# A change to a kernel

A Trainium2 kernel in raw Bass. Each change is traced through the code before it is run; then its result is given, and at the end why.

## The inputs

The reference program's inputs, by name, type and shape:

~~~text
L0_attn_x: float32 [4, 1024, 256]
L0_attn_Wqkvg: float32 [1024, 256]
L0_attn_bqkvg: float32 [1024]
L0_attn_wave_frequency: float32 [16]
L0_attn_wave_damping: float32 [16]
L0_attn_wave_phase: float32 [16]
L0_attn_field_coupling: float32 [16, 16]
L0_attn_Wout: float32 [256, 256]
L0_attn_bout: float32 [256]
L0_ffn_w_gate: float32 [704, 256]
L0_ffn_w_up: float32 [704, 256]
L0_ffn_w_down: float32 [256, 704]
L1_attn_w_qkv: float32 [256, 768]
L1_attn_w_out: float32 [256, 256]
L1_attn_b_out: float32 [256]
L1_ffn_Wr: float32 [256, 8]
L1_ffn_Wg: float32 [8, 256, 512]
L1_ffn_Wu: float32 [8, 256, 512]
L1_ffn_Wd: float32 [8, 512, 256]
L1_ffn_Sg: float32 [256, 512]
L1_ffn_Su: float32 [256, 512]
L1_ffn_Sd: float32 [512, 256]
~~~

## The kernel

This version passes the check below. Parts that the changes do not touch are left out, as marked.

~~~python
import concourse.bass as bass
from concourse import mybir
from contextlib import ExitStack
F32 = mybir.dt.float32
F32R = mybir.dt.float32r
BF16, F16 = mybir.dt.bfloat16, mybir.dt.float16
U32, U16 = mybir.dt.uint32, mybir.dt.uint16
ALU = mybir.AluOpType
ACT = mybir.ActivationFunctionType
AX = mybir.AxisListType
P = 128
B, N, D = 4, 1024, 256
# ... lines 13 to 16 left out
NCH = T // 512
# ... lines 18 to 41 left out
GROUPS = ((DIRECT, 8),) + tuple((i, min(i + 4, NE)) for i in range(8, NE, 4))
# ... lines 43 to 45 left out
AHEAD = 2
# ... lines 47 to 56 left out
XB, HB = 2 * D // BLK, 2 * FF // BLK
# ... lines 58 to 60 left out
def live(u, first, end):
    return not isinstance(u, int) or first <= u < end
def halves(c, h):
    return c // 2 * 3 + h if isinstance(c, int) else (c - h) + (c - h) // 2 + h
def build(nc, cst, xT, x, wqkvgT, wave_cols, bias_cols, coupling_rows, woutT, bout, wgu_rows, wd_rows, wqk_T, wo_rows, bo, wr, experts, out):
    ctx = ExitStack()
    with ctx:
# ... lines 68 to 193 left out
        inner = [nc.alloc_sbuf_tensor_at(f"inner{c}", [P, 4, CH], F32, offset=base + place["at"] - 8 * 1024 * (3 - c)) for c in range(AHEAD)]
# ... lines 195 to 322 left out
        def _(act):
# ... lines 324 to 371 left out
            for i, (table, turns) in enumerate(TABLES):
# ... lines 373 to 390 left out
            def normalise(b):
                act.wait_ge(rs_done, b + 1)
                for i in range(TB):
                    last_ = act.activation(X[:, b * TB + i], X[:, b * TB + i], ACT.Identity, scale=rstd[:, i:i + 1], bias=nmr[:, i:i + 1])
                last_.then_inc(ln_done, 1)
            for b in range(1, B):
                batch(b, (b - 1) % 2)
                if b > 1:
                    normalise(b - 2)
            wave(B - 1, (B - 1) % 2)
            normalise(B - 2)
# ... lines 402 to 419 left out
            normalise(B - 1)
# ... lines 421 to 433 left out
            def normalise(v, par):
                act.wait_ge(b_rs, v + 1)
                for i in range(2):
                    last_ = act.activation(X[:, 2 * v + i], X[:, 2 * v + i], ACT.Identity, scale=brs[:, par, i:i + 1], bias=bnm[:, par, i:i + 1])
                last_.then_inc(b_ln, 1)
            def step(u, par):
                if live(u, 3, NP + 3):
                    h_high(2 * u - 5, 1)
                if live(u, 4, NP + 4):
                    normalise(u - 4, par)
# ... lines 444 to 506 left out
            normalise(NP - 4, 0)
            h_size(NP - 1, 1)
            h_high(NT - 4, 0)
            fold_high()
            h_high(NT - 3, 1)
            normalise(NP - 3, 1)
            h_high(NT - 2, 0)
            y_high(0, 0)
            h_high(NT - 1, 1)
            x_high(1, 1)
            normalise(NP - 2, 0)
            act.preload_act_table(ACT.Exp)
            z_high(0, 0)
            normalise(NP - 1, 1)
            def rows_copied(c):
                act.wait_ge(d_rt, c + 1)
                wait(act, d_xlo, c - RX + 1)
                bank = c % 2 * 4
                act.activation(rx[:, c % RX], PS[:, bank:bank + 2], ACT.Copy).then_inc(d_rx, 1)
            def step_chunk(c, h):
                if live(c, 0, NCH):
                    exponentials(c, 0)
                if live(c, -2, NCH - 2):
                    x_high(c + 2, h)
                if live(c, 0, NCH):
                    exponentials(c, 1)
                if live(c, -1, NCH - 1):
                    y_high(c + 1, 1 - h)
                if live(c, 0, NCH):
                    p_high(c)
                if live(c, -1, NCH - 1):
                    z_high(c + 1, 1 - h)
                if isinstance(c, int) and c == NCH - 1:
                    rows_copied(0)
                    rows_copied(1)
                if isinstance(c, int) and c == NCH:
                    for n in range(2, 5):
                        rows_copied(n)
                if live(c, 1, NCH + 1):
                    normalise_chunk(c - 1, 1 - h)
            for c in range(2):
                step_chunk(c, c % 2)
            act.wait_ge(d_raw, 32)
            act.activation(hi_of[2], raw_of[2][:], ACT.Copy).then_inc(d_shi, 1)
            with act.Fori(1, B - 1) as b:
                for h in range(2):
                    step_chunk(2 * b + h, h)
            act.activation(SWh[:], shared_raw[:], ACT.Copy).then_inc(d_shi, 1)
            for c in range(NCH - 2, NCH + 1):
                step_chunk(c, c % 2)
            def x_high(n, h, rows):
                act.activation(DTh[:, h], rows, ACT.Copy).then_inc(d_xhi, 1)
            def x_high_late(n):
                act.wait_ge(d_lx, 16 * (n - AHEAD + 1))
                x_high(n, n % 2, late_rows[:])
            def load_rows(n):
                act.dma_start(late_rows[:], XTD[n]).then_inc(d_lx, 16)
            for n in range(AHEAD):
                x_high(n, n, rx[:, n])
            for c in range(5, NCH - 1):
                rows_copied(c)
            act.wait_ge(d_raw, 48)
            act.activation(hi_of[0], raw_of[0][:], ACT.Copy).then_inc(d_shi, 1)
            rows_copied(NCH - 1)
            act.wait_ge(d_max, 1)
            act.activation(sco[:], sco[:], ACT.Exp).then_inc(d_exp, 1)
            act.preload_act_table(ACT.Silu)
            act.wait_ge(xt_kept, 16 * (NCH - AHEAD))
            for n in range(4 * AHEAD):
                act.wait_ge(d_gu, n + 1)
                wait(act, d_hb, n - 1)
                act.activation(gs[:, n % 2], PS[:, 2 + 2 * (n % 2)], ACT.Silu).then_inc(d_si, 1)
            def normalise(c, first, end):
                act.wait_ge(d_rs, c + 1)
                for i in range(first, end):
                    last_ = act.activation(X[:, 4 * c + i], X[:, 4 * c + i], ACT.Identity, scale=rstd4[:, c, i:i + 1], bias=nmr4[:, c, i:i + 1])
                if end == 4 or c == NCH - 1:
                    last_.then_inc(d_ln, 1)
            def shared(c, chunks=((), (), (), ())):
                for j in range(4):
                    n = 4 * c + j
# ... lines 588 to 599 stand in the diff
                if c < NCH - 1:
                    x_high_late(c + 1)
            def x_high_e(i, h):
                act.wait_ge(e_t, i + 1)
                wait(act, e_gu, i - 1)
                act.activation(xeh[:, h].rearrange("p a c -> p (a c)"), PS[:, h, 0:D], ACT.Copy).then_inc(e_xhi, 1)
            def silu_e(i, h):
                act.wait_ge(e_gu, i + 1)
                wait(act, e_hb, i - 1)
                act.activation(gs[:, h], PS[:, 2], ACT.Silu).then_inc(e_si, 1)
            def h_high_e(i, h):
                act.wait_ge(e_ht, i + 1)
                wait(act, e_dn, i - 1)
                act.activation(heh[:, h].rearrange("p a c -> p (a c)"), PS[:, 4 + h], ACT.Copy).then_inc(e_hhi, 1)
            def rows(i, h):
                act.dma_start(xe[:, h], XS[bass.ds(i * P, P)]).then_inc(d_xe[h], 16)
            def tile(i, h, groups=None, first=False, final=False):
                if not first:
                    h_high_e(i - 1, 1 - h)
                silu_e(i, h)
                if not final:
                    x_high_e(i + 1, 1 - h)
                    if not isinstance(i, int) or DIRECT <= i + 3 < NE:
                        if groups is not None:
                            act.wait_ge(d_rows, 16 * groups)
                        rows(i + 3, 1 - h)
            x_high_e(0, 0)
            tile(0, 0, first=True)
            for i in range(1, 5):
                tile(i, i % 2, groups=1 if i == 3 else None)
            with act.Fori(0, NE // 4 - 2) as g:
                for i in range(5, 9):
                    tile(4 * g + i, i % 2, groups=g + 2 if i == 5 else None)
            act.wait_ge(d_rows, 16 * len(GROUPS))
            load_rows(AHEAD)
            for i in range(4 * (NE // 4) - 3, NE):
                tile(i, i % 2, final=i == NE - 1)
# ... lines 637 to 648 stand in the diff
            pool.memset(zrow[:], 0.0)
            def split_low(b, h):
                pool.wait_ge(x_hi, 2 * b + h + 1)
                pool.tensor_tensor(xl[:, h], xraw[:, h], xh[:, h].bitcast(F32), ALU.subtract).then_inc(x_lo, 1)
            split_low(0, 0)
            split_low(0, 1)
            pool.wait_ge(ld_c, 16)
            pool.wait_ge(dve_s, 2)
            pool.tensor_tensor(cpe[:], cpe[:], cs[:, 2].unsqueeze(2).to_broadcast([P, KD, HEADS]), ALU.mult)
            pool.drain()
            for m in range(KD):
                pool.tensor_tensor(QG[:, m, 1, CH:CH + D].rearrange("p (j d) -> p j d", d=HD),
                                   cpe[:, m].unsqueeze(2).to_broadcast([P, HEADS, HD]),
                                   C[:, C_CHAN:C_CHAN + HD].unsqueeze(1).to_broadcast([P, HEADS, HD]),
                                   ALU.mult).then_inc(mix_set, 1)
            def inverse_deviation(b):
                pool.wait_ge(mv_done, b + 1)
                wait(pool, ln_done, b)
                pool.tensor_tensor(rstd[:], mv[:, :, 1], C[:, C_EPS:C_EPS + TB], ALU.add)
                pool.tensor_tensor(nmr[:], zrow[:, 0:TB], mv[:, :, 0], ALU.subtract)
                pool.drain()
                pool.tensor_tensor(rstd[:], rstd[:], C[:, C_HALF:C_HALF + TB], ALU.pow)
                pool.drain()
                pool.tensor_tensor(nmr[:], nmr[:], rstd[:], ALU.mult).then_inc(rs_done, 1)
            split_low(1, 0)
            for m in range(KD):
                pool.wait_ge(act_s, 14 + m)
                pool.tensor_tensor(Wv[:, 0, m, 0:CH], Wv[:, 0, m, 0:CH], cosB[:, m], ALU.mult).then_inc(kernel_set, 1)
            split_low(1, 1)
            with pool.Fori(1, B - 1) as b:
                for h in range(2):
                    split_low(b + 1, h)
                inverse_deviation(b - 1)
            inverse_deviation(B - 2)
            def dequantise(dst, x_, s_, n, done):
                pool.tensor_tensor(dst.rearrange("p (b e) -> p b e", e=BLK), x_.rearrange("p (b e) -> p b e", e=BLK),
                                   s_.unsqueeze(2).to_broadcast([P, n // BLK, BLK]), ALU.mult).then_inc(done, 1)
            def x_grid(u, par):
                pool.wait_ge(xq_a, u + 1)
                wait(pool, xt, u)
                dequantise(bq[:], bx[:, par], qsc[:, par, 0:XB], 2 * D, xq_b)
            def dequantise_weights(g):
                pool.wait_ge(q_grid, g + 1)
                dequantise(wrow[:, g], wq1[g % 2][:], wsc[:, g % 2], 2 * FFP, wq_b)
            dequantise_weights(0)
            dequantise_weights(1)
            x_grid(0, 0)
            inverse_deviation(B - 1)
            pool.wait_ge(ln_done, B)
            pool.memset(hq[:, :, :, FF:], 0.0)
            def h_grid(v, par):
                pool.wait_ge(q_grid, v + 4)
                wait(pool, ht, 2 * v - 2)
                for i in range(2):
                    half = slice(i * FF, (i + 1) * FF)
                    dequantise(hq[:, par, i, 0:FF], hx[:, par, half],
                               qsc[:, 1 - par, XB + i * FF // BLK:XB + (i + 1) * FF // BLK], FF, hq_b)
            def deviation(v, par):
                pool.wait_ge(b_mv, v + 1)
                wait(pool, b_ln, v - 1)
                pool.tensor_tensor(brs[:, par], bmv[:, par, :, 1], C[:, C_EPS:C_EPS + 2], ALU.add)
                pool.tensor_tensor(bnm[:, par], zrow[:, 0:2], bmv[:, par, :, 0], ALU.subtract)
                pool.drain()
                pool.tensor_tensor(brs[:, par], brs[:, par], C[:, C_HALF:C_HALF + 2], ALU.pow)
                pool.drain()
                pool.tensor_tensor(bnm[:, par], bnm[:, par], brs[:, par], ALU.mult).then_inc(b_rs, 1)
            def step(u, par):
                if live(u, -1, NP - 2):
                    x_grid(u + 2, par)
                if live(u, 3, NP + 3):
                    deviation(u - 3, 1 - par)
                if live(u, 1, NP + 1):
                    h_grid(u - 1, 1 - par)
            step(-1, 1)
            dequantise_weights(2)
            for u in range(4):
                step(u, u % 2)
            with pool.Fori(2, NP // 2 - 1) as r:
                step(2 * r, 0)
                step(2 * r + 1, 1)
# ... lines 729 to 768 left out
                pool.tensor_tensor(lo, raw, hi.bitcast(F32), ALU.subtract).then_inc(w_ready, 1)
            def split_part(e, n):
                place_, half, cols = (e + 2) % SLOTS, n % 2, slice(n // 2 * 2 * D, (n // 2 + 1) * 2 * D)
                hi, lo, raw = (t[:, cols].rearrange("p (n d) -> p n d", d=D) for t in (hi_of[place_], lo_of[place_], raw_of[place_]))
                if half == 0:
                    pool.tensor_tensor(hi, raw, zrow[:, :].unsqueeze(1).to_broadcast([P, 2, D]), ALU.add).then_inc(high_part, 1)
                else:
                    pool.wait_ge(high_part, PARTS // 2 * (e - 2) + n // 2 + 1)
                    last_ = pool.tensor_tensor(lo, raw, hi.bitcast(F32), ALU.subtract)
                    if n == PARTS - 1:
                        last_.then_inc(w_ready, 1)
            def fetch(out_, i, done):
                pool.indirect_dma_start(out=out_, out_offset=None, in_=XD,
                                        in_offset=bass.IndirectOffsetOnAxis(ap=token_of[:, i:i + 1], axis=0)).then_inc(done, 16)
            def keep(g):
                first, end = GROUPS[g]
                pool.wait_ge(d_stage[g % 2], 16 * sum(GROUPS[n][1] - GROUPS[n][0] for n in range(g % 2, g + 1, 2)))
                wait(pool, d_rows, 16 * g)
                pool.dma_start(XS[first * P:end * P].rearrange("(n p) d -> p n d", p=P), stages[g % STAGES][:, 0:end - first]).then_inc(d_rows, 16)
            def gather_tokens(first, end, split=None, part=0, every_=2):
                for g in range(first, end):
                    if g >= STAGES:
                        pool.wait_ge(d_rows, 16 * (g - STAGES + 1))
                    for n, i in enumerate(range(*GROUPS[g])):
                        fetch(stages[g % STAGES][:, n], i, d_stage[g % 2])
                        if split is not None and n % every_ == every_ - 1:
                            split_part(split, part)
                            part += 1
                    if g > 0:
                        keep(g - 1)
            def load_expert(e):
                if e >= SLOTS:
                    used = pool.value_load(cum_tiles[0:1, e - SLOTS:e - SLOTS + 1], min_val=1, max_val=NE)
                    pool.wait_ge(e_dn, used)
                    pool.tensor_tensor(freed[:], zrow[:, 0:4], zrow[:, 0:4], ALU.add)
                pool.dma_start(raw_of[(e + 2) % SLOTS][:], experts[e]).then_inc(d_raw2, 16)
            def loaded(e):
                pool.wait_ge(d_raw2, 16 * (e - 1))
                split_expert(e)
            pool.wait_ge(x_kept, 16 * NCH)
            pool.wait_ge(d_token_of, 1)
            for i in range(DIRECT):
                if i >= 2:
                    pool.wait_ge((d_row0, d_row1)[i % 2], 16 * (i // 2))
                fetch(xe[:, i] if i < 2 else xd[:, i - 2], i, (d_row0, d_row1)[i % 2])
            load_expert(2)
            gather_tokens(0, 2)
            pool.wait_ge(d_dn, 2 * AHEAD)
            pool.wait_ge(d_raw2, 16)
            gather_tokens(2, 8, split=2)
            gather_tokens(8, 9)
            load_expert(3)
            gather_tokens(9, 10)
            pool.wait_ge(d_raw2, 16 * 2)
            gather_tokens(10, 12, split=3, every_=1)
            gather_tokens(12, 14, split=3, part=8)
            gather_tokens(14, len(GROUPS))
            load_expert(4)
            keep(len(GROUPS) - 1)
            loaded(4)
            for e in range(5, E):
                load_expert(e)
                loaded(e)
            def gather(c):
                for t in range(4):
                    for j in range(2):
                        pool.indirect_dma_start(out=gathered[c][:, j, t], out_offset=None, in_=YS,
                                                in_offset=bass.IndirectOffsetOnAxis(ap=pos[:, j, 4 * c + t:4 * c + t + 1], axis=0)
                                                ).then_inc(d_gr[c], 16)
                        pool.tensor_tensor(pause[:, 4 * c + t, j], zrow[:, 0:28], zrow[:, 0:28], ALU.add)
            def deviation4(n, first, end):
                pool.wait_ge(d_mv, end)
                chunks = slice(first, end)
                eps, half = (C[:, at:at + 4].unsqueeze(1).to_broadcast([P, end - first, 4]) for at in (C_EPS, C_HALF))
                zeros = zrow[:, 0:4].unsqueeze(1).to_broadcast([P, end - first, 4])
                pool.tensor_tensor(rstd4[:, chunks], mv4[:, chunks, :, 1], eps, ALU.add)
                pool.tensor_tensor(nmr4[:, chunks], zeros, mv4[:, chunks, :, 0], ALU.subtract).then_inc(p_dev, 1)
                pool.wait_ge(p_dev, 2 * n + 1)
                pool.tensor_tensor(rstd4[:, chunks], rstd4[:, chunks], half, ALU.pow).then_inc(p_dev, 1)
                pool.wait_ge(p_dev, 2 * n + 2)
# ... lines 849 to 860 stand in the diff
            dve.tensor_reduce(cs[:, 0], cpl[:], AX.X, ALU.max, negate=True).then_inc(dve_s, 1)
            dve.wait_ge(ld_wc, 32)
            dve.tensor_scalar(sm[:, 6], wc[:, 0], 0.15915494309189535, None, ALU.mult)
            dve.tensor_scalar(sm[:, 7], wc[:, 2], 0.15915494309189535, None, ALU.mult)
            dve.tensor_scalar(nbc[:], bc[:, 6:8], 0.5, None, ALU.mult)
            dve.memset(sm[:, 14], 0.25)
            dve.memset(sm[:, 15], 0.0)
            dve.drain()
            dve.tensor_scalar(sm[:, 4].bitcast(U32), sm[:, 6].bitcast(U32), 0xFFFFF000, None, ALU.bitwise_and)
            dve.tensor_scalar(sm[:, 13], sm[:, 7], ROUND, ROUND, ALU.add, ALU.subtract)
            dve.drain()
            dve.tensor_tensor(sm[:, 5], sm[:, 6], sm[:, 4], ALU.subtract)
            dve.tensor_tensor(sm[:, 17], sm[:, 7], sm[:, 13], ALU.subtract)
            dve.drain()
            dve.tensor_scalar(sm[:, 16], sm[:, 17], 0.25, None, ALU.add)
            dve.drain()
            for i in range(4):
                dve.tensor_scalar(sm[:, PHASE[i]], sm[:, 14 + i], TWO_PI, None, ALU.mult)
            for k in range(KD):
                dve.wait_ge(wq_hi, k + 1)
                dve.tensor_tensor(WQl[:, k], wraw[:, k], WQh[:, k].bitcast(F32), ALU.subtract).then_inc(wq_lo, 1)
            dve.wait_ge(act_s, 2)
            dve.reciprocal(cs[:, 2], cs[:, 1]).then_inc(dve_s, 1)
            dve.wait_ge(ld_c, 16)
            iota = C[:, C_IOTA:C_IOTA + CH]
            for m in range(KD):
                dve.tensor_scalar(F1[:, m], iota, sm[:, 4, m:m + 1], None, ALU.mult)
                dve.tensor_scalar(F2[:, m], iota, sm[:, 5, m:m + 1], None, ALU.mult)
            dve.drain()
            dve.tensor_scalar(S1[:], F1[:], ROUND, ROUND, ALU.add, ALU.subtract)
            dve.tensor_scalar(S2[:], F2[:], ROUND, ROUND, ALU.add, ALU.subtract)
            dve.drain()
            dve.tensor_tensor(F1[:], F1[:], S1[:], ALU.subtract)
            dve.tensor_tensor(F2[:], F2[:], S2[:], ALU.subtract)
            dve.drain()
            dve.tensor_tensor(Wv[:, 0, :, 0:CH], F1[:], F2[:], ALU.add)
            dve.drain()
            for i, (table, turns) in enumerate(TABLES):
                for m in range(KD):
                    dve.tensor_scalar(turns[:, m], Wv[:, 0, m, 0:CH], sm[:, 14 + i, m:m + 1], ROUND, ALU.add, ALU.add)
                dve.drain()
                dve.scalar_tensor_tensor(turns[:, 0:KD], turns[:, 0:KD], ROUND, Wv[:, 0, :, 0:CH], ALU.subtract, ALU.subtract).then_inc(turns_done, 1)
            dve.wait_ge(ld_wo, 32)
            dve.tensor_copy(onr[:], C[0:2, C_ONE:C_ONE + P])
            dve.tensor_copy(obr[:, 1], ob[:])
            dve.drain()
            dve.tensor_tensor(obr[:, 0], ob[:], obr[:, 1].bitcast(F32), ALU.subtract)
            dve.drain()
            dve.tensor_copy(obr[0:1, 0], ob[0:1, :]).then_inc(ob_rows, 1)
            def queries(c):
                for m in range(KD):
                    dve.wait_ge(act_q, KD * c + m + 1)
                    dve.scalar_tensor_tensor(qf[:, m], eq[:, m], 1.0, rq[:, m], ALU.min, ALU.add).then_inc(dve_a, 1)
            def keys(c):
                for m in range(KD):
                    dve.wait_ge(act_k, KD * c + m + 1)
                    dve.scalar_tensor_tensor(kf[:, m], ek[:, m], 1.0, rk[:, m], ALU.min, ALU.add).then_inc(dve_a, 1)
            def half(b, par, h):
                c = 2 * b + h
                tok = slice(h * CH, (h + 1) * CH)
                if h == 0:
                    queries(c)
                    keys(c)
                else:
                    keys(c)
                    queries(c)
                dve.drain()
                for m in range(KD):
                    dve.wait_ge(act_g, KD * c + m + 1)
                    dve.scalar_tensor_tensor(QG[:, m, par, tok], eg[:, m], 1.0, qf[:, m], ALU.add, ALU.mult).then_inc(dve_a, 1)
                for m in range(KD):
                    dve.wait_ge(proj, 8 * c + ORDER[h].index(6 + m) + 1)
                    if h == 0:
                        dve.scalar_tensor_tensor(DEP[:, m], PS[:, 6 + m], bc[:, 4 + m:5 + m], kf[:, m],
                                                 ALU.add, ALU.mult).then_inc(dve_v, 1)
                    else:
                        dve.scalar_tensor_tensor(kf[:, m], PS[:, 6 + m], bc[:, 4 + m:5 + m], kf[:, m],
                                                 ALU.add, ALU.mult, accum_out=dsum[:, m, 0:1]).then_inc(dve_v, 1)
                dve.drain()
            half(0, 0, 0)
# ... lines 941 to 1104 left out
            def step(u, par):
# ... lines 1106 to 1111 left out
                if has_x or has_h:
                    part = slice(0 if has_x else XB, XB + HB if has_h else XB)
                    scales(qsc[:, par, part], qinv[:, part])
# ... lines 1115 to 1256 left out
            for n in range(AHEAD):
# ... lines 1258 to 1278 left out
            for j, (oh, top) in enumerate(((oh1, rt[2]), (oh2, rt[3]))):
# ... lines 1280 to 1289 left out
                if j == 0:
                    dve.scalar_tensor_tensor(sco[:], oh[:], -2.0, sco[:], ALU.mult, ALU.add)
                    dve.wait_ge(xt_kept, 16 * (NCH - AHEAD))
# ... lines 1293 to 1325 left out
                              C[:, C_IOTA:C_IOTA + NE + 1].unsqueeze(2).to_broadcast([P, NE + 1, E]), ALU.is_le)
            hidden(1, 0)
            dve.drain()
            dve.tensor_scalar(r8[3][:], r8[3][:], float(P), None, ALU.mult)
            dve.tensor_reduce(past[:], bigt[:], AX.X, ALU.add)
            dve.drain()
            dve.tensor_tensor(slot[:], slot[:], every(r8[3][:]), ALU.add)
            dve.drain()
            for j, oh in enumerate((oh1, oh2)):
                dve.tensor_tensor(tmp[:], slot[:], oh[:], ALU.mult)
                dve.drain()
                dve.tensor_reduce(posf[:, :, j], tmp[:], AX.X, ALU.add)
                dve.drain()
            dve.tensor_copy(pos[:], posf[:].rearrange("p t j -> p j t"))
            dve.tensor_scalar(tilef[:], posf[:], 1.0 / P, 0.5 / P - 0.5, ALU.mult, ALU.add)
            hidden(1, 1)
            dve.drain()
            dve.tensor_scalar(tile_of[:].rearrange("p t j d -> p (t j) d"), twice(tilef[:]), ROUND, ROUND, ALU.add, ALU.subtract)
            dve.drain()
            dve.scalar_tensor_tensor(row_of[:].rearrange("p t j d -> p (t j) d"), tile_of[:].rearrange("p t j d -> p (t j) d"), -float(P),
                                     twice(posf[:]), ALU.mult, ALU.add)
            each_tile = in_tile[:].rearrange("p t j (n d) -> p (t j) n d", d=2)
            dve.tensor_tensor(each_tile, pairs(columns[:, 0:NE + 1], 2 * NT), doubled(tile_of[:], (NE + 1) // 2), ALU.is_equal)
            hidden(1, 2)
            dve.drain()
            dve.tensor_tensor(each_tile, each_tile, doubled(tokens[:].rearrange("p t (j d) -> p t j d", d=2), (NE + 1) // 2),
                              ALU.mult).then_inc(d_tile, 1)
            def added(c):
                for w in range(2):
                    dve.wait_ge(d_dn, 2 * c + w + 1)
                    rows = X[:, 4 * c + 2 * w:4 * c + 2 * w + 2]
                    src = PS[:, (4 if c == 1 else 6) + w].rearrange("p (t d) -> p t d", d=D)
                    dve.tensor_tensor(rows, src, rows, ALU.add).then_inc(d_add, 1)
            dve.wait_ge(x_kept, 16 * NCH)
            for q in range(4):
                dve.tensor_tensor(in_row[:, 8 * q:8 * q + 8].rearrange("p t j (n d) -> p (t j) n d", d=2), pairs(columns[:], 16),
                                  doubled(row_of[:, 8 * q:8 * q + 8], P // 2), ALU.is_equal).then_inc(d_row, 1)
                if q == 0:
                    hidden(1, 3)
            dve.tensor_scalar(past[:], past[:], float(E - 1), None, ALU.min)
            dve.drain()
            dve.tensor_scalar(third[:], past[:], 1.0 / SLOTS, 1.0 / SLOTS, ALU.mult, ALU.add)
            dve.drain()
            dve.tensor_scalar(third[:], third[:], ROUND, ROUND, ALU.add, ALU.subtract)
            dve.drain()
            dve.tensor_scalar(past[:], past[:], float(E + 1), 2.0 * E, ALU.mult, ALU.add)
            dve.drain()
            dve.scalar_tensor_tensor(of_tile[:], third[:], -float(SLOTS * E), past[:], ALU.mult, ALU.add)
            dve.wait_ge(d_table, 1)
            dve.tensor_scalar(token_of[:], PS[:, 0, 0:NE], float(TOKEN_0), None, ALU.add).then_inc(d_token_of, 1)
            added(0)
            def gated(c, part):
                if part == 0:
                    dve.wait_ge(d_gr[c], 16 * 8)
                dve.drain()
                for t in range(2 * (part % 2), 2 * (part % 2) + 2):
                    at = 4 * c + t
                    dve.scalar_tensor_tensor(X[:, at], gathered[c][:, part // 2, t], gate[:, part // 2, at:at + 1], X[:, at], ALU.mult, ALU.add)
            def statistics(c):
                h = c % 2 * 4
                dve.drain()
                for i in range(4):
                    dve.bn_stats(st6[:, h + i], X[:, 4 * c + i])
                dve.drain()
                for i in range(4):
                    last_ = dve.bn_aggr(mv4[:, c, i], st6[:, h + i])
                last_.then_inc(d_mv, 1)
            def shared(c, parts=((), (), (), ()), done=()):
                for j in range(4):
                    n = 4 * c + j
                    dve.wait_ge(d_si, n + 1)
                    wait(dve, d_hhi, n - 1 - 4 * AHEAD)
                    dve.tensor_tensor(hb[:, j % 2], PS[:, 3 + 2 * (j % 2)], gs[:, j % 2], ALU.mult).then_inc(d_hb, 1)
                    for piece in parts[j][:1]:
                        gated(*piece)
                    dve.wait_ge(d_hhi, n + 1 - 4 * AHEAD)
                    dve.tensor_tensor(Hl[:, j], hb[:, j % 2], Hh[:, j].bitcast(F32), ALU.subtract).then_inc(d_hlo, 1)
                    for piece in parts[j][1:]:
                        gated(*piece)
                if c < NCH - 1:
# ... lines 1406 to 1411 stand in the diff
                dve.tensor_tensor(xel[:, h].rearrange("p a c -> p (a c)"), PS[:, h, 0:D],
                                  xeh[:, h].rearrange("p a c -> p (a c)").bitcast(F32), ALU.subtract).then_inc(e_xlo, 1)
            def hidden_e(i, h):
                dve.wait_ge(e_si, i + 1)
                wait(dve, e_ht, i - 1)
                dve.tensor_tensor(hb[:, h], PS[:, 3], gs[:, h], ALU.mult).then_inc(e_hb, 1)
            def h_low_e(i, h):
                dve.wait_ge(e_hhi, i + 1)
                dve.tensor_tensor(hel[:, h].rearrange("p a c -> p (a c)"), PS[:, 4 + h],
                                  heh[:, h].rearrange("p a c -> p (a c)").bitcast(F32), ALU.subtract).then_inc(e_hlo, 1)
            def y_out(i, h):
                dve.wait_ge(e_dn, i + 1)
                if not isinstance(i, int) or i >= 2:
                    dve.wait_ge(e_st[h], 8 * (i - h))
                dve.tensor_copy(ye[:, h], PS[:, 6 + h, 0:D]).then_inc(e_y, 1)
            def tile(i, h, first=False, final=False):
                if not first:
                    h_low_e(i - 1, 1 - h)
                hidden_e(i, h)
                if not final:
                    x_low_e(i + 1, 1 - h)
                if not first:
                    y_out(i - 1, 1 - h)
            x_low_e(0, 0)
            added(1)
            tile(0, 0, first=True)
            tile(1, 1)
            tile(2, 0)
            with dve.Fori(1, (NE - 5) // 2) as r:
                tile(2 * r + 1, 1)
                tile(2 * r + 2, 0)
            for i in range(NE - 4, NE):
                tile(i, i % 2, final=i == NE - 1)
                if i == NE - 3:
                    x_low_late(AHEAD)
            h_low_e(NE - 1, 0)
            y_out(NE - 1, 0)
            dve.wait_ge(d_rows, 16 * len(GROUPS))
            shared(2)
# ... lines 1451 to 1458 stand in the diff
                at = 4 * (NCH - 1) + i
                last_ = dve.tensor_scalar(X[:, at], X[:, at], rstd4[:, NCH - 1, i:i + 1], nmr4[:, NCH - 1, i:i + 1], ALU.mult, ALU.add)
            last_.then_inc(d_last, 1)
        @block.tensor
        def _(pe):
            def three(out_, wh, wl, vh, vl, first, last_):
                pe.matmul(out_, wh, vh, start=first, stop=False)
                pe.matmul(out_, wh, vl, start=False, stop=False)
                return pe.matmul(out_, wl, vh, start=False, stop=last_)
            def project(b, h):
                c = 2 * b + h
                pe.wait_ge(x_lo, c + 1)
                for j in ORDER[h]:
                    o = COLUMN[j]
                    if j < 6:
                        wait(pe, (act_q, act_g, act_k)[j // 2], KD * (c - 1) + j % 2 + 1)
                    else:
                        wait(pe, dve_v, KD * (c - 1) + j - 5)
                    if h == 1 and j < 2:
                        wait(pe, wave0, KD * (b - 1) + j + 1)
                    if h == 0 and 2 <= j < 6:
                        wait(pe, ln_sum, TB // 2 * (b - 1))
                    for k in range(KD):
                        mm = three(PS[:, j], WQh[:, k, o * P:(o + 1) * P], WQl[:, k, o * P:(o + 1) * P],
                                   xh[:, h, k], xl[:, h, k], k == 0, k == KD - 1)
                    mm.then_inc(proj, 1)
            def couple(b, c):
                pe.wait_ge(mix_scaled, KD)
                pe.wait_ge(y_sum, b + 1)
                for m in range(KD):
                    pe.wait_ge(act_q, KD * c + m + 1)
                    for k in range(KD):
                        mm = pe.matmul(PS[:, m], MC[:, k, m * P:(m + 1) * P], Y[:, k], start=k == 0, stop=k == KD - 1)
                    mm.then_inc(coup, 1)
            def out_project(b, c):
                pe.wait_ge(ob_rows, 1)
                pe.wait_ge(act_g, KD * (c + 1))
                pe.wait_ge(act_k, KD * (c + 1))
                for i in range(TB // 2):
                    pe.matmul(PS[:, 2 + i].rearrange("p (t d) -> p t d", d=D), onr[:], obr[:, 0].unsqueeze(1).to_broadcast([2, 2, D]),
                              start=True, stop=False)
                pe.wait_ge(w_tail, KD * (b + 1))
                for i in range(TB):
                    for k in range(KD):
                        mm = pe.matmul(PS[:, 2 + i // 2, (i % 2) * D:(i % 2 + 1) * D], Wv[:, b % 2, k, i * P:(i + 1) * P], woraw[:, k],
                                       start=False, stop=k == KD - 1 and i % 2 == 1)
                    mm.then_inc(oproj, 1)
            pe.wait_ge(wq_lo, KD)
            project(0, 0)
            pe.wait_ge(ld_c, 16)
            pe.wait_ge(mix_set, KD)
            for k in range(KD):
                pe.wait_ge(act_q, k + 1)
                for m in range(KD):
                    t = pe.transpose(PS[:, k, m * P:(m + 1) * P], QG[:, m, 1, CH + k * P:CH + (k + 1) * P], ident)
                t.then_inc(pe_s, 1)
            pe.wait_ge(act_s, 5)
            project(0, 1)
            for b in range(1, B):
                project(b, 0)
                couple(b - 1, 2 * b)
                project(b, 1)
                out_project(b - 1, 2 * b + 1)
            couple(B - 1, 2 * B - 1)
            pe.wait_ge(ln_sum, TB // 2 * (B - 1))
            out_project(B - 1, 2 * B - 1)
            def weights_transpose(g):
                pe.wait_ge(wq_b, g // 2 + 1)
                if g < 4:
                    wait(pe, wt_lo, g - 1)
                else:
                    pe.wait_ge(wt_lo, 4)
                    pe.wait_ge(wt_hi, g)
                for j in range(6):
                    if g < 4:
                        src = wrow[:, g // 2, j * D + (g % 2) * P:j * D + (g % 2 + 1) * P]
                    else:
                        i = 3 * (g - 4) + j // 2
                        src = wrow[:, 2, (j % 2) * FFP + i * P:(j % 2) * FFP + (i + 1) * P]
                    t = pe.transpose(weights[g][2][:, j * P:(j + 1) * P], src, ident)
# ... lines 1539 to 1759 left out
            def down_s(c):
                wait(pe, d_add, 2 * c)
                for j in range(4):
                    n = 4 * c + j
                    pe.wait_ge(d_hlo, n + 1 - 4 * AHEAD)
# ... lines 1765 to 1804 left out
            def tile(i, h, before=None, first=False, final=False):
                place = place_of(i)
                expert, at = place % E, place // E * SLOT
                if not first:
# ... lines 1809 to 1816 left out
                if not first:
# ... lines 1818 to 1834 left out
            at = tile(0, 0, first=True)
            pe.wait_ge(d_add, 2 * AHEAD)
# ... lines 1837 to 1849 left out
            for c in range(AHEAD, NCH):
# ... lines 1851 to 1915 left out
~~~

## The check

Each version is built for the chip and then run in the instruction-level simulator with its race detector on. The run must end, and the outputs must be finite and agree with the reference within bounds. A version can fail by a data race, a semaphore race, a deadlock, NaN or inf, wrong values, a read of memory that it has not written, or a refusal by the build. The simulator fills memory that was never written with NaN and refuses most reads of bytes that still belong to an earlier tile.

## Change 1, to the kernel above

~~~diff
--- before.py
+++ after.py
@@ -588,12 +588,12 @@
                     act.wait_ge(d_gu, n + 1)
                     act.wait_ge(d_hb, n - 1)
                     act.activation(gs[:, j % 2], PS[:, 2 + 2 * (j % 2)], ACT.Silu).then_inc(d_si, 1)
-                    for piece in chunks[j]:
-                        normalise(*piece)
                     act.wait_ge(d_hb, n + 1)
                     if j == 0:
                         act.wait_ge(d_dn, 2 * c)
                     act.activation(Hh[:, j], hb[:, j % 2], ACT.Copy).then_inc(d_hhi, 1)
+                    for piece in chunks[j]:
+                        normalise(*piece)
                     if j == 1 and c < NCH - 1:
                         act.wait_ge(d_xlo, c + 1)
                         load_rows(c + 1)
@@ -637,12 +637,12 @@
                 if i == NE - 3:
                     x_high_late(AHEAD)
             h_high_e(NE - 1, 0)
-            for c in range(AHEAD, NCH - 2):
+            for c in range(AHEAD, 5):
                 shared(c)
-            shared(NCH - 2, chunks=((), (), ((0, 0, 2),), ((0, 2, 4),)))
-            shared(NCH - 1, chunks=(((1, 0, 2),), ((1, 2, 4),), ((2, 0, 2),), ((2, 2, 4),)))
-            for c in range(3, NCH - 1):
-                normalise(c, 0, 4)
+            shared(5, chunks=((), (), (), ((0, 0, 4),)))
+            shared(6, chunks=(((1, 0, 4),), (), (), ((2, 0, 4),)))
+            shared(7, chunks=((), ((3, 0, 4),), ((4, 0, 4),), ((5, 0, 4),)))
+            normalise(6, 0, 4)
             normalise(NCH - 1, 0, 2)
         @block.gpsimd
         def _(pool):
@@ -849,12 +849,16 @@
                 pool.tensor_tensor(nmr4[:, chunks], nmr4[:, chunks], rstd4[:, chunks], ALU.mult).then_inc(d_rs, end - first)
             pool.wait_ge(e_st0, 16 * ((NE + 1) // 2))
             pool.wait_ge(e_st1, 16 * (NE // 2))
-            for c in range(NCH - 1):
+            for c in range(5):
                 gather(c)
             deviation4(0, 0, 2)
-            gather(NCH - 1)
-            for n, (first, end) in enumerate(((2, 5), (5, 6), (6, 7), (7, 8))):
-                deviation4(n + 1, first, end)
+            gather(5)
+            deviation4(1, 2, 3)
+            gather(6)
+            deviation4(2, 3, 6)
+            gather(7)
+            deviation4(3, 6, 7)
+            deviation4(4, 7, 8)
         @block.vector
         def _(dve):
             dve.wait_ge(ld_cp, 16)
@@ -1406,6 +1410,9 @@
                     x_low_late(c + 1)
                 for d in done:
                     statistics(d)
+                if c == NCH - 1:
+                    for part in range(4):
+                        gated(c, part)
                 added(c)
             def x_low_e(i, h):
                 dve.wait_ge(e_xhi, i + 1)
@@ -1451,8 +1458,8 @@
             shared(3, (((0, 0),), ((0, 1),), ((0, 2),), ((0, 3), (1, 0))), (0,))
             shared(4, (((1, 1),), ((1, 2), (1, 3)), ((2, 0),), ((2, 1), (2, 2))), (1,))
             shared(5, (((2, 3),), ((3, 0), (3, 1)), ((3, 2),), ((3, 3), (4, 0))), (2,))
-            shared(6, (((4, 1), (4, 2)), ((4, 3),), ((5, 0), (5, 1)), ((5, 2), (5, 3))), (3, 4))
-            shared(7, (((6, 0),), ((6, 1), (6, 2)), ((6, 3), (7, 0)), ((7, 1), (7, 2), (7, 3))), (5, 6))
+            shared(6, (((4, 1), (4, 2)), ((4, 3),), ((5, 0), (5, 1)), ((5, 2), (5, 3))), (3, 4, 5))
+            shared(7, (((6, 0),), ((6, 1), (6, 2)), ((6, 3),), ()), (6,))
             statistics(NCH - 1)
             dve.wait_ge(d_rs, NCH)
             for i in range(2, 4):
~~~

### Trace

1. The hunks in order.
- ACT `shared`: the `normalise(*piece)` loop moves from before the `d_hb` wait to after the `Hh` copy.
- ACT tail: the pieces are now (0) in shared(5), (1) and (2) in shared(6), and (3), (4), (5) in shared(7), followed by `normalise(6, 0, 4)` and `normalise(7, 0, 2)`. Touched: X, `d_rs`, `d_ln`.
- Pool: gathers 5, 6 and 7 are interleaved with `deviation4` over (0,2), (2,3), (3,6), (6,7), (7,8). Touched: `d_gr`, `d_mv`, `p_dev`, `d_rs`, `rstd4`, `nmr4`.
- DVE `shared`: for c == 7, four `gated(7, part)` calls now stand between the statistics and `added(7)`.
- DVE calls: statistics(5) moves into shared(6), and the parts of chunk 7 leave the j loop.

2. Do the `d_mv` counts still match? Each `statistics` call increments once. shared(3) gives 1, shared(4) 2, shared(5) 3, shared(6) 6 (chunks 3, 4, 5), shared(7) 7, and the final call 8. Pool waits for `d_mv` at 2, 3, 6, 7, 8 in order. Chunks also complete in order 0..7, so each threshold names the right chunks.

3. `d_rs` rises by `end - first`: 2, 3, 6, 7, 8. ACT waits `d_rs` c+1, and chunk 3 waits for 4, which only the step of 3 can meet. That increment sits on the last multiply, which writes all of `rstd4[:, 3:6]` and `nmr4[:, 3:6]`'s final values after the `p_dev` waits. DVE still waits NCH = 8 before the last two rows.

4. `p_dev`: n runs 0..4, each call increments twice, and the waits are 2n+1 and 2n+2. For n = 2 they are 5 and 6, after four earlier increments. The sequence is the former one, with no gap and no double use.

5. Can the new Pool order starve DVE? gather(5) follows `deviation4(0, 0, 2)`, which needs `d_mv` 2, set at the end of DVE shared(4). DVE first wants gather 5 in shared(6), j = 2. gather(6) needs only `d_mv` 3 before it, from the end of shared(5), and is wanted in shared(7). gather(7) follows `deviation4(2, 3, 6)`, which needs `d_mv` 6 from the end of shared(6), and is wanted after statistics(6). Nothing DVE must pass to raise those counts depends on the delayed gather, so this side has no cycle.

6. Can ACT block DVE? In ACT shared(5), j = 3, `normalise(0, 0, 4)` needs `d_rs` 1, which follows the end of DVE shared(4). In shared(6), j = 0 needs `d_rs` 2, already due; j = 3 needs 3, from statistics(2) at the end of DVE shared(5). `x_high_late(7)` comes only after that, and DVE's `x_low_late(7)` waits on it, but statistics(2) came earlier. In shared(7), j = 1 needs 4, which comes from statistics(3), (4), (5) in DVE shared(6). DVE reaches those without anything from ACT shared(7). The chain ends.

7. Does the shift inside ACT `shared` alter `d_hhi`? The copy still waits `d_hb` n+1 and increments once, and `load_rows` keeps its `d_xlo` wait. `d_ln` gets one increment per chunk, 0 to 7 in order, because every piece has end == 4 or c == 7. The output queue's waits on `d_ln` are left out, but its counts keep their meaning.

8. Are the statistics taken on finished rows? Chunk 5: the last gated pieces are (5,2), (5,3) at j = 3 of shared(6), and `added(5)` ran at the end of shared(5). Chunk 6: (6,3) runs at j = 2 of shared(7) and `added(6)` ended shared(6). `statistics` opens with `dve.drain()`. In the triple (3, 4, 5), h is 4, 0, 4; statistics(5) reuses st6[4:8] only after drains that follow chunk 3's `bn_aggr`. All ordered.

9. Now the added loop. For c = 7 the issue order is: drain, part 0 on X[28], X[29]; drain, part 1 on X[30], X[31]; drain, part 2 on X[28], X[29]; drain, part 3 on X[30], X[31]; then directly `added(c)`. All four parts read gathered[7] after `d_gr[7]` reaches 128, so that data has landed.

10. `added(7)` with w = 0 waits `d_dn` 15 and reads and writes X[28:30]. Their last writer is part 2, and part 3's leading drain separates it. This half is safe.

11. With w = 1 it waits `d_dn` 16 and then runs `dve.tensor_tensor(rows, src, rows, ALU.add)` on X[30:32]. Those rows were last written by part 3's two `scalar_tensor_tensor` instructions. Does anything stand between? No drain follows part 3, and its instructions increment nothing. The only intervening matter is the w = 0 add and two waits on `d_dn`, a PE count. Could `d_dn` carry an order from part 3? PE's `down_s` waits `d_hlo`, which DVE raises at the `Hl` subtraction, before any gated(7) call, and `d_add` 14, raised in shared(6). Neither covers part 3.

12. Does the Vector queue itself order it? The Trainium skill's VectorE page says that its own per-op flush does not make a same-engine read-after-write safe, and asks for a semaphore; it measured one intervening op as enough on silicon. That measurement is not an ordering edge for a race detector. The kernel itself drains between `bn_stats` and `bn_aggr` although other instructions stand between each pair, and drains in front of every gated part. Formerly (7,3) was followed by statistics(5) and (6), whose drains came before `added(7)`; the move past those statistics took that separation away.

13. The values would probably come out right in an ordered simulation, since gated and added only sum into X. The following `statistics(7)` drains, so X[28:32] is settled before `bn_stats`.

14. Forecast: counts, gathers and cross-engine waits hold together and no deadlock appears. The fault is the undrained pair, part 3 of gated(7) writing X[30:32] and `added(7)` w = 1 reading and rewriting it, present on every schedule. The race detector is expected to report it as a data race. The remaining doubt is whether the detector accepts queue order with an op between.

Verdict before the run: it fails with a data race (chance of passing: 19 in 100).

### Result

The version failed with a data race.

~~~text
RaceCondition: Single-core race (core 0)
READ(X_49) without proper synchronization with prior op WRITE(X_49) which is DVE instruction #1318, but this READ is only synchronized with DVE instructions through #1317.
Prior Instruction I-4434 : DVE TensorScalarPtr out=[dt.float32@X_49_set+7680:[[8192, 128], [1, 256]]] in=[dt.float32@gathered7_213_set+1536:[[2048, 128], [1, 256]], dt.float32@gate_149_set+62:[[64, 128], [1, 1]], dt.float32@X_49_set+7680:[[8192, 128], [1, 256]]] op0=AluOpType.mult reverse0=False op1=AluOpType.add reverse1=False apply_transpose=False is_tensor_scalar_addr=False is_scalar_tensor_tensor=True is_tensor_tensor_scan=False negate_second_output=False 
Current Instruction I-4439 : DVE TensorTensor wait:S[d_dn]>=16 out=[dt.float32@X_49_set+7680:[[8192, 128], [1, 512]]] in=[dt.float32@PS_set+3584:[[4096, 128], [1, 512]], dt.float32@X_49_set+7680:[[8192, 128], [1, 512]]] op=AluOpType.add  update:S[d_add]++1
~~~

## Trying a fix

Step 11 found it: I-4434, write #1318 at offset 7680, is part 3 of gated(7) on X[:, 30]; I-4439 is added(7) with w = 1, ordered only through #1317. A repair must supply a drain between the new loop and added(c).

~~~diff
--- before.py
+++ after.py
@@ -1414,4 +1414,5 @@
                     for part in range(4):
                         gated(c, part)
+                    dve.drain()
                 added(c)
             def x_low_e(i, h):
~~~

The drain completes both part 3 writes, to X[:, 30] and X[:, 31], before either add of added(7) is issued, and statistics(7) still opens with its own drain. It waits only for earlier DVE work and changes no semaphore count, so it adds no cycle and takes no memory. The remaining risk is a second fault that the race hid in the moved ACT pieces or the split Pool gathers; the traced counts of d_mv, d_rs and p_dev speak against one. Chance of passing: 92 in 100.

The patched version passed the check.

The run confirms that the drain removes the reported race and that the check finds no second fault behind it; the patched version was not run on a chip. The patch cures the fault. "A repair must supply a drain" is too strong: a semaphore increment on part 3 with a wait before the w = 1 add would order the pair too. The drain also stands before the w = 0 add, which was already ordered after part 2.

## Why change 1 failed

The deciding rule comes from the message: queue order on DVE, even with instructions between, is not synchronization. Before the change, the drains in `statistics(5)` and `statistics(6)` stood between the last part and the add.

Chip harm is unclear. The Trainium skill's VectorE page says the engine's own pipeline flush does not make a same-engine read-after-write safe, yet it measured that one intervening DVE op removes the stale read. That is a measurement of other cases; this one was not run on a chip.

The trace in hindsight. Step 11 decided it, by asking what stands between the last write and the w = 1 add; step 12 added what had protected the pair before. The doubt left in step 14, whether the detector accepts queue order with an op between, is settled: it does not. The patched version's pass bears out steps 5 and 6, which expected no deadlock. Step 3 is wrong in one detail: the last multiply writes only `nmr4`. The final `rstd4` values come from the `pow` before it, which raises `p_dev`, and Pool waits for that count before the multiply, so the increment of `d_rs` still covers both. Step 7 left the output queue's `d_ln` waits to unprinted lines, and step 11 relied on `down_s`, which is printed only in part.

To carry over. When a write to a buffer, or a later access to it, is moved so that calls containing drains no longer stand between them, check that a drain or a semaphore still stands between its last write and the next same-engine read of those rows; instructions in between, and waits on another engine's count that does not cover that write, do not satisfy this checker.
